# A change to a kernel

A Trainium2 kernel in raw Bass. Each change is traced through the code before it is run; then its result is given, and at the end why.

## The inputs

The reference program's inputs, by name, type and shape:

~~~text
x: float32 [1024, 512]
src: int32 [17408]
dst: int32 [17408]
L0_gnn_W_rel1: float32 [512, 512]
L0_gnn_b_rel1: float32 [512]
L0_gnn_W_root1: float32 [512, 512]
L0_gnn_W_lin1: float32 [512, 512]
L0_gnn_b_lin1: float32 [512]
L0_gnn_W_rel2: float32 [512, 512]
L0_gnn_b_rel2: float32 [512]
L0_gnn_W_root2: float32 [512, 512]
L0_gnn_W_lin2: float32 [512, 512]
L0_gnn_b_lin2: float32 [512]
L0_mix_ln1_s: float32 [2, 512]
L0_mix_ln1_b: float32 [2, 512]
L0_mix_Wq: float32 [2, 512, 512]
L0_mix_bq: float32 [2, 512]
L0_mix_Wk: float32 [2, 512, 512]
L0_mix_bk: float32 [2, 512]
L0_mix_Wv: float32 [2, 512, 512]
L0_mix_bv: float32 [2, 512]
L0_mix_Wo: float32 [2, 512, 512]
L0_mix_bo: float32 [2, 512]
L0_mix_proj: float32 [2, 256, 64]
L0_mix_ln2_s: float32 [2, 512]
L0_mix_ln2_b: float32 [2, 512]
L0_mix_W1: float32 [2, 512, 2048]
L0_mix_b1: float32 [2, 2048]
L0_mix_W2: float32 [2, 2048, 512]
L0_mix_b2: float32 [2, 512]
L0_ffn_router_w: float32 [512, 8]
L0_ffn_w1: float32 [8, 512, 32]
L0_ffn_b1: float32 [8, 32]
L0_ffn_w2: float32 [8, 32, 512]
L0_ffn_b2: float32 [8, 512]
L0_ffn_gamma: float32 [8, 512]
L0_ffn_beta: float32 [8, 512]
~~~

## The kernel

This version passes the check below. Parts that the changes do not touch are left out, as marked.

~~~python
import concourse.bass as bass
from concourse import mybir
from contextlib import ExitStack
N, D, P = 1024, 512, 128
NT, KT = N // P, D // P
H = 2
NH, DH, M = 8, 64, 256
MT = M // P
E_TOT = 2 * 8192 + 1024
EC = E_TOT // P
WIN, NW = 64, N // 64
FIXED, LOOPED = 8, 2
# ... lines 13 to 17 left out
EPS_LN, EPS_MOE, EPS_K = 1e-5, 1e-6, 1e-4
# ... lines 19 to 31 left out
STEPS = NH // 2 * (NT // 2)
# ... lines 33 to 40 left out
QK_ORDER = by_halves(("k",)) + by_halves(("q",))
# ... lines 42 to 59 left out
def ffn_sequence():
    yield from F0_ORDER[:KT]
    for kind, c in FFN_ORDER:
        for block in F0_ORDER[KT:] if (kind, c) == ("f", 0) else ffn_blocks(kind, c):
            yield block
            if block[0] != "n2" and window_behind(block) is not None:
                yield "win", window_behind(block)
def ffn_ring_a():
    return [block for block in ffn_sequence() if block[0] != "g"]
def query_ring():
    scored = [[("ddq", g, j) for j in range(2)] for g in range(STEPS)]
    turned = [[("tr", g, j) for j in range(2)] for g in range(STEPS)]
    return scored[0] + [job for g in range(1, STEPS) for job in scored[g] + turned[g - 1]] + turned[-1]
LATER_A = (
    QK_ORDER
    + query_ring()
    + [("o", h, k) for h in range(H) for k in range(KT)]
    + ffn_ring_a()
)
A_JOBS = [numbered(N1_ORDER + (XT_ORDER if L == 0 else []) + LATER_A) for L in range(LAYERS)]
A_OFF = [0, len(A_JOBS[0])]
def attention_order():
    for g in range(STEPS + 2):
        pair, s = divmod(g, NT // 2)
        if g < STEPS:
            yield "ddq", g
# ... lines 86 to 96 stand in the diff
    pair, s = divmod(g, NT // 2)
    return pair + 1, range(2 * s, 2 * s + 2)
def ring_v_attention():
    for what, g in attention_order():
        if what == "ddk":
# ... lines 102 to 108 stand in the diff
    + [("norm", 0), ("turned", 0), ("norm", 1)]
    + ddk_jobs(0, range(2)) + [("turned", 1)] + ddk_jobs(0, range(2, NT // 2))
    + [("norm", 2), ("turned", 2), ("norm", 3)]
    + list(ring_v_attention())
    + [("wo", t) for t in range(NT)]
    + [("g", c, t) for c in range(FC) for t in range(NT)]
)
NV = len(MIX_V)
def slot_user(n):
    if n < 7:
        return "a", ("ddq", STEPS - 1, 1)
    if n == 7:
        return "v", ("wo", NT - 1)
# ... lines 122 to 127 left out
NS = len(MIX_SPLIT)
# ... lines 129 to 155 left out
def build(nc, x, ends_c, wstream, cols, rows, projt, gcols, b1col, small, w2, ident_c, headmask_c,
          repl_c, iota_c, group_c, window_c, iota8_c, high_c, xt_d, adj_d, out):
    ctx = ExitStack()
    with ctx:
        sem = lambda name: ctx.enter_context(nc.semaphore(name))
        sb = lambda name, shape, dt=f32: ctx.enter_context(nc.sbuf_tensor(name, shape, dt))
        ident = sb("ident", [P, P])
        iota8 = sb("iota8", [P, 2 * EXP])
        high_rows = sb("high_rows", [3 * SET, 3])
        headmask = sb("headmask", [P, KT, NH])
        headmask_r = sb("headmask_r", [P, KT, NH], f32r)
        vsum = sb("vsum", [P, NH // 2, 2 * (DH + 1)])
# ... lines 168 to 170 left out
        ndiag = sb("ndiag", [P, 2, NT, NH])
# ... lines 172 to 178 left out
        kmax = sb("kmax", [P, NH // 2, 2, NT // 2])
        kmax1 = sb("kmax1", [P, NH // 2, 2])
        kall = sb("kall", [P, NH // 2, 2])
        nkall = sb("nkall", [P, NH // 2, 2])
        kbias = sb("kbias", [P, NH // 2, 2, NT])
        qmax = sb("qmax", [P, 2, 2, 2])
        qbias = sb("qbias", [P, 4, 2, 2])
        rden = sb("rden", [P, 2, 2, 2])
        eps_k = sb("eps_k", [P, 1])
# ... lines 188 to 195 left out
        KB = 1024
        offs, top = {}, (nc.sbuf_base + 31) // 32 * 32
        for name, size in [("slots", 64 * KB), ("stage", 8 * KB), ("xm", 16 * KB), ("ht", 32 * KB), ("q", 16 * KB),
                           ("k", 16 * KB), ("v", 16 * KB + 256), ("nat", 16 * KB), ("work", 8 * KB), ("rows", 6 * KB + 32),
                           ("ctx", 2 * KB + 32), ("proj", 2 * KB), ("hots", 14 * KB + 128)]:
# ... lines 201 to 204 left out
        at = lambda name, shape, dt, region, skip=0: nc.alloc_sbuf_tensor_at(name, shape, dt, offset=offs[region] + skip)
# ... lines 206 to 209 left out
        hT = at("ht_hi", [P, KT, N], f32r, "ht"), at("ht_lo", [P, KT, N], f32r, "ht", 16 * KB)
        kS = [at(f"k_part{j}", [P, NH // 2, N], f32r, region) for j, region in enumerate("qk")]
        qS = [at(f"q_part{j}", [P, NH // 2, N], f32r, "slots", 8 * KB + 32 * KB * j) for j in range(2)]
        V = at("v_sb", [P, NT, NH // 2, 2 * (DH + 1)], f32, "v")
        nat = at("nat", [P, NT, D], f32, "nat")
        nat1 = at("nat1", [P, NT, D], f32, "k")
        sq = at("sq", [P, 2, 512], f32, "work")
        sq_lo = at("sq_lo", [P, 2, 512], f32r, "work")
        sq_hi = at("sq_hi", [P, 2, 512], f32r, "work", 4 * KB)
        norm_rows = at("norm_rows", [NH, 512], f32, "rows")
        expk = [at(f"expk{n}", [P, 2, NT, M], f32, region) for n, region in enumerate(("nat", "ht"))]
        work = at("work", [P, 4, 512], f32, "work")
# ... lines 222 to 228 stand in the diff
        xt_lo = at("xt_lo", [P, KT, N], f32r, "nat")
        x_again = [at(f"x_again{h}", [P, NT // 2, D], f32, "slots", 24 * KB + 32 * KB * h) for h in range(2)]
        adj = at("adj", [P, NT, N], f32, "q")
        Pr = at("p_hi", [P, NT, D], f32r, "v"), at("p_lo", [P, NT, D], f32r, "v", 16 * KB)
        hot_key = at("hot_key", [P, FIXED, 512], bf16, "hots")
        hot_low = at("hot_low", [P, FIXED, P], bf16, "hots", 8 * KB)
        more_key = at("more_key", [P, LOOPED, 512], bf16, "hots", 10 * KB)
        more_low = at("more_low", [P, LOOPED, P], bf16, "hots", 12 * KB)
        key = at("key", [P, FIELD + LOOPED + FIXED], f32, "hots", 12 * KB + 512)
        low_src = at("low_src", [P, FIELD + LOOPED + FIXED], f16, "hots", 13 * KB + 576)
        key_win = at("key_win", [P, FIXED], f32, "hots", 14 * KB + 96)
        low_win = at("low_win", [P, FIXED], f16, "hots", 14 * KB + 64)
        iota = at("iota", [P, 512], f16, "rows", 4 * KB)
        adj_win = [at("adj_win0", [P, NT, WIN], f32, "ctx"), at("adj_win1", [P, NT, WIN], f32, "proj")]
# ... lines 243 to 251 left out
        h1 = at("h1", [P, 2, N], f32, "q")
# ... lines 253 to 263 left out
        router_r = at("router_r", [P, KT, 2 * EXP], f32r, "ctx")
        logit = at("logit", [P, NT, EXP], f32, "ctx", 256)
        best = at("best", [P, NT, 8], f32, "ctx", 512)
        besti = at("besti", [P, NT, 8], u32, "ctx", 768)
        bestf = at("bestf", [P, NT, 8], f32, "ctx", 1024)
        gated = at("gated", [P, 2, NT, EXP], f32, "ctx", 1280)
        gated_hi = at("gated_hi", [P, NT, EXP], f32r, "ctx", 1792)
        hm = [at(f"hm{k}", [P, 2, N], f32, "v", 8 * KB * k) for k in range(2)]
        hotT = at("hot_t", [3 * SET, N], f32r, "nat")
        hot = at("hot", [P, NT, 3 * SET], f32, "nat", 4 * KB)
        logit2 = at("logit2", [P, NT, 2 * EXP], f32, "nat", 7 * KB)
        logit_t = at("logit_t", [2 * EXP, N], f32, "nat", 8 * KB)
        zz = [at(f"z{q}", [P, HALF_NT, D], f32, "slots", 16 * KB + 32 * KB * q) for q in range(2)]
        weighted = [at(f"weighted{n}", [P, 2, D], f32, "slots", 8 * KB + 4 * KB * (n % 2) + 32 * KB * (n // 2)) for n in range(4)]
        psA = ctx.enter_context(nc.psum_tensor("ps_a", [P, BANKS, 512], f32))
        psV = ctx.enter_context(nc.psum_tensor("ps_v", [P, BANKS, 512], f32))
        a_full, a_empty = sem("a_full"), sem("a_empty")
        v_full, v_empty = sem("v_full"), sem("v_empty")
        consts_in, col_in, par_in, ends_in, iota_in, ident_in, again_in = (sem(s) for s in
            ("consts_in", "col_in", "par_in", "ends_in", "iota_in", "ident_in", "again_in"))
        x_in = [sem("x_in0"), sem("x_in1")]
        rstd_x_ready = sem("rstd_x_ready")
        xt_stored, xt_in, xt_high = sem("xt_stored"), sem("xt_in"), sem("xt_high")
        w_in = [sem("w_in0"), sem("w_in1")]
        w_split = sem("w_split")
        staged, split = sem("staged"), sem("split")
        sq_high, sq_split, sq_summed, mask_ready = sem("sq_high"), sem("sq_split"), sem("sq_summed"), sem("mask_ready")
        sq_ready, hi_ready, proj_split = sem("sq_ready"), sem("hi_ready"), sem("proj_split")
        normed = sem("normed")
# ... lines 293 to 298 stand in the diff
        p_chain = sem("p_chain")
        hot_ready = sem("hot_ready")
        span_ready, span_all, bounds_ready = sem("span_ready"), sem("span_all"), sem("bounds_ready")
        more_ready = [sem(f"more_ready{w}") for w in range(NW)]
        more_used = [sem(f"more_used{w}") for w in range(NW)]
        most_ready, most_all, most_loaded = sem("most_ready"), sem("most_all"), sem("most_loaded")
        adj_stored, adj_in = [sem("adj_stored0"), sem("adj_stored1")], [sem("adj_in0"), sem("adj_in1")]
        gate_in, gate_exp = sem("gate_in"), sem("gate_exp")
        hots_ready, stored = sem("hots_ready"), sem("stored")
        rows_in, small_in, small_ready = sem("rows_in"), sem("small_in"), sem("small_ready")
        turn_high, squared = sem("turn_high"), sem("squared")
        square_eps, square_root, scale_ready = sem("square_eps"), sem("square_root"), sem("scale_ready")
        pair_summed, summed, last_added, last_summed = (sem(s) for s in ("pair_summed", "summed", "last_added", "last_summed"))
        w_high, high, p_high = sem("w_high"), sem("high"), sem("p_high")
        held = sem("held")
        stats_done, x_normed, nkall_done = sem("stats_done"), sem("x_normed"), sem("nkall_done")
        qmax_done, rden_done, ends_done = sem("qmax_done"), sem("rden_done"), sem("ends_done")
# ... lines 316 to 332 left out
        def nodes(t):
            return slice(t * P, (t + 1) * P)
        def half(h):
            return slice(h * 512, (h + 1) * 512)
# ... lines 337 to 343 left out
        def taken_v(engine, *name):
            engine.wait_ge(v_empty, done(TV + TAIL_V[name]))
        block = ctx.enter_context(nc.Block())
        @block.sync
        def _(sp):
            for t in range(1, NT, 2):
                sp.dma_start(nat[:, t, :], x[t * P:(t + 1) * P, :]).then_inc(x_in[t // 4], 16)
                if t == 3:
                    sp.dma_start(ident[:], ident_c).then_inc(ident_in, 16)
# ... lines 353 to 383 left out
        def _(pe):
# ... lines 385 to 395 left out
            def bank_v(i, base=0):
                pe.wait_ge(v_empty, base + free(i))
# ... lines 398 to 413 left out
            def mix_layer(L):
                MIX_A, a0, v0, s0 = A_JOBS[L], A_OFF[L], L * NV, L * NS
                def bank(ring, name):
                    return bank_a(MIX_A[name], a0) if ring == "a" else bank_v(MIX_V[name], v0)
                def written_a(name):
                    pe.wait_ge(a_empty, a0 + done(MIX_A[name]))
                def written_v(name):
                    pe.wait_ge(v_empty, v0 + done(MIX_V[name]))
# ... lines 422 to 440 left out
                def sum_squares(n):
# ... lines 442 to 446 left out
                    pe.wait_ge(sq_split, L * len(QK_ORDER) + (n + 1))
# ... lines 448 to 450 left out
                    last.then_inc(*((v_full, 1) if m == KT - 1 else (sq_summed, 1)))
                def turn_norms(quarter):
# ... lines 453 to 458 left out
                    last.then_inc(v_full, 1)
                def scores(source, pair, s, banks, full):
                    for n in range(2):
                        for part_, i in ((0, 0), (0, 1), (1, 0)):
                            for j in range(2):
                                head = slice(DH * j, DH * (j + 1))
                                last = nc.tensor.matmul(banks[j][:, M * n:M * (n + 1)],
                                                        source[part_][head, pair, nodes(2 * s + n)], proj_r[i][head, :],
# ... lines 467 to 469 left out
                def ddk(pair, tiles=range(NT // 2)):
                    for s in tiles:
                        scores(kS, pair, s, [bank("v", ("ddk", pair, s, j)) for j in range(2)], v_full)
                def count_window(block):
# ... lines 474 to 477 left out
                    ps = bank("a", ("win", n))
# ... lines 479 to 487 left out
                    nc.tensor.matmul(ps, hot_low[:, FIXED - 1, :], hot_key[:, FIXED - 1, :], start=False,
                                     stop=True).then_inc(a_full, 1)
# ... lines 490 to 493 left out
                for t in range(NT):
                    need_split(("n1", t // 4, KT - 1))
                    into_nat(slot, hT, t, bank("v", ("v", t))).then_inc(v_full, 1)
# ... lines 497 to 503 left out
                for i, name in enumerate(QK_ORDER):
                    which, m, h = name
                    slot = weight_slot(which)
                    into_t(slot, hT, m, h, bank("a", name)).then_inc(a_full, 1)
# ... lines 508 to 517 left out
                sum_squares(len(QK_ORDER) - 1)
                for what, g in attention_order():
                    pair, s = divmod(g, NT // 2)
                    if what == "ddk":
                        ddk(*ddk_ahead(g))
                        if g == 0:
                            turn_norms(3)
                    elif what == "ddq":
                        if s == 0:
                            written_a(("q", pair, H - 1))
                        scores(qS, pair, s, [bank("a", ("ddq", g, j)) for j in range(2)], a_full)
                    elif what == "tr":
                        for j in range(2):
# ... lines 531 to 562 stand in the diff
                        turn(bank("a", ("o", h, k)), [V[:, 4 * h + n, k, 1:1 + P] for n in range(4)], a_full)
                slot = weight_slot("o")
                for t in range(NT):
                    written_a(("o", t // 4, KT - 1))
                    into_nat(slot, hT, t, bank("v", ("wo", t))).then_inc(v_full, 1)
                    if t == NT - 3:
                        for name in F0_ORDER[:KT]:
                            turn_normed(name)
                for kind, c in FFN_ORDER:
                    slot = weight_slot((kind, c))
                    if kind == "f":
                        for name in by_halves(("f", c)) if c else F0_ORDER[KT:]:
                            if name[0] == "n2":
                                turn_normed(name)
                                continue
                            _, _, m, h = name
                            need_split(("n2", h, KT - 1))
                            into_t(slot, hT, m, h, bank("a", name)).then_inc(a_full, 1)
                            count_window(name)
                    else:
                        need_split(("f", c, KT - 1, H - 1))
                        for t in range(NT):
                            into_nat(slot, fT[c % 2], t, bank("v", ("g", c, t))).then_inc(v_full, 1)
# ... lines 586 to 592 left out
            for t in range(NT):
                into_nat(slot_of(0), hT, t, bank_v(GV + t)).then_inc(v_full, 1)
            def turn_experts_input(h):
                pe.wait_ge(normed, NORM_M + HALF_NT * (h + 1))
                for k in range(KT):
                    turn(bank_a(TA + TAIL_A["turn", h, k]), [Xf[h][:, n, nodes(k)] for n in range(HALF_NT)], a_full)
            def tail_bank(*name):
                return bank_v(TV + TAIL_V[name])
            def lin(t):
# ... lines 602 to 605 left out
                for k in range(KT):
                    last = mm3(ps, part(hT, k, nodes(t % HALF_NT)), weight(2, k), False, k == KT - 1)
                last.then_inc(v_full, 1)
            x0 = SLOTS - 1
            w1 = [w[:, x0, 0:2, :].rearrange("p a b -> p (a b)").rearrange("p (k n) -> p k n", k=KT) for w in (Whi, Wlo)]
            def hidden(h):
                for m in range(2):
                    ps = bank_a(TA + TAIL_A["hidden", h, m])
                    for k in range(KT):
                        last = mm3(ps, part(w1, k, nodes(m)), part(xfT[h], k, slice(0, 512)), k == 0, k == KT - 1)
                    last.then_inc(a_full, 1)
            def route(h):
# ... lines 618 to 623 left out
                last.then_inc(a_full, 1)
            def turn_logits(h):
# ... lines 626 to 630 left out
                last.then_inc(v_full, 1)
            def turn_hots(h):
# ... lines 633 to 636 left out
                last.then_inc(v_full, 1)
            def rows_of(q, count=2 * EXP):
                return slice(SET * q, SET * q + count)
            def spread_hots(h):
                taken_v(pe, "hot", h)
                for _, q, m, _ in masks(h):
                    nc.tensor.matmul(tail_bank("mask", q, m, h), repl_r[rows_of(q, EXP), nodes(m)],
                                     hotT[rows_of(q, EXP), half(h)], start=True, stop=True).then_inc(v_full, 1)
            def second_layer(q, t):
# ... lines 646 to 649 left out
                nc.tensor.matmul(ps, hotT[rows_of(q), nodes(t)], small_r[rows_of(q), 0, :], start=False,
                                 stop=True).then_inc(v_full, 1)
            def pick_scales(t):
                nc.tensor.matmul(tail_bank("beta", t), hotT[rows_of(2, 3 * EXP), nodes(t)], small_r[rows_of(2, 3 * EXP), 0, :],
                                 start=True, stop=True).then_inc(v_full, 1)
                for q in range(2):
                    nc.tensor.matmul(tail_bank("gamma", q, t), hotT[rows_of(q), nodes(t)], small_r[rows_of(q), 1, :],
                                     start=True, stop=True).then_inc(v_full, 1)
            largest = [None]
            for L in range(LAYERS):
# ... lines 660 to 666 left out
                def conv(h, m):
                    if (h, m) != (0, 1):
                        root_part(h, m, range(KT - 1), True)
                    if (h, m) == (0, 0):
                        root_part(0, 1, range(KT - 1), True)
                        pe.wait_ge(v_empty, L * NT + done(GV + NT - 1))
# ... lines 673 to 688 left out
                    root_part(h, m, [KT - 1], False).then_inc(a_full, 1)
# ... lines 690 to 692 left out
                if L < LAYERS - 1:
# ... lines 694 to 696 left out
                    for h in range(H):
                        pe.wait_ge(split, L * 16 + done(SP_G + KT * (h + 1) - 1))
                        for m in range(KT):
                            into_t(slot_of(2), hT, m, h, bank_a(GA + 8 + h * KT + m, L * 16)).then_inc(a_full, 1)
                    pe.wait_ge(w_split, (W_GNN + GNN_SLOTS + 1) * PIECES)
                    for t in range(NT):
                        if t % 4 == 0:
                            pe.wait_ge(split, L * 16 + done(SP_G + 11 + t))
                        into_nat(slot_of(0), hT, t, bank_v(GV + NT + t, L * NT)).then_inc(v_full, 1)
# ... lines 706 to 745 left out
        def _(act):
# ... lines 747 to 750 left out
            def evacuate(i, n, base_a, base_s, func, own_wait=False, **how):
                act.wait_ge(a_full, base_a + (i + 1))
# ... lines 753 to 755 left out
                nc.scalar.activation(work[:, n % 4, :], psA[:, i % BANKS, :], func, **how).then_inc(a_empty, 1)
# ... lines 757 to 768 left out
            def mix_layer(L):
                MIX_A, a0, s0, v0 = A_JOBS[L], A_OFF[L], L * NS, L * NV
# ... lines 771 to 784 left out
                if L == 0:
                    for name in XT_ORDER:
                        _, h, k = name
                        act.wait_ge(a_full, a0 + (MIX_A[name] + 1))
# ... lines 789 to 791 left out
                def exp_k(pair, first, last):
                    act.wait_ge(kbias_ready, L * (NH // 2) + (pair + 1))
                    for n in range(first, last):
                        j, t = divmod(n, NT)
                        nc.scalar.activation(expk[pair % 2][:, j, t, :], expk[pair % 2][:, j, t, :], ACT.Exp, scale=DN,
                                             bias=kbias[:, pair, j, t:t + 1]).then_inc(expk_done, 1)
                for n, name in enumerate(QK_ORDER):
# ... lines 799 to 801 left out
                    act.wait_ge(a_full, a0 + (i + 1))
                    if n >= 2:
                        if (n - 1) % KT:
                            act.wait_ge(sq_summed, L * 12 + (n - 1 - (n - 1) // KT))
                        else:
                            act.wait_ge(v_full, v0 + (MIX_V[("norm", (n - 2) // KT)] + 1))
# ... lines 808 to 813 left out
                def take_turned(g):
                    for j in range(2):
                        i = MIX_A[("tr", g, j)]
                        act.wait_ge(a_full, a0 + (i + 1))
                        if g:
                            act.wait_ge(v_full, v0 + (MIX_V[("at", g - 1, j)] + 1))
                        nc.scalar.activation(work[:, 2 + j, :], psA[:, i % BANKS, :], ACT.Identity,
                                             bias=eps_k[:]).then_inc(a_empty, 1)
                act.wait_ge(vsum_added, 1)
                for g in range(STEPS):
                    pair, s = divmod(g, NT // 2)
                    for j in range(2):
                        i = MIX_A[("ddq", g, j)]
                        act.wait_ge(qbias_ready, L * 2 * STEPS + (2 * g + j + 1))
                        if g:
                            act.wait_ge(a_full, a0 + (MIX_A[("tr", g - 1, j)] + 1))
# ... lines 830 to 841 left out
                for h in range(H):
                    for k in range(KT):
                        i = MIX_A[("o", h, k)]
                        act.wait_ge(a_full, a0 + (i + 1))
                        nc.scalar.activation(hT[0][:, k, half(h)], psA[:, i % BANKS, :], ACT.Copy).then_inc(o_high, 1)
                act.wait_ge(v_empty, v0 + done(MIX_V[("wo", 0)]))
                act.dma_start(iota[:], iota_c.partition_broadcast(P)).then_inc(iota_in, 16)
                def take_window(n):
                    w, i = L * (NW // LAYERS) + n, MIX_A[("win", n)]
                    act.wait_ge(a_full, a0 + (i + 1))
# ... lines 852 to 855 left out
                    act.wait_ge(a_empty, a0 + done(i))
                    act.dma_start(adj_d[:, :, w * WIN:(w + 1) * WIN], adj_win[w % 2][:]).then_inc(adj_stored[w % 2], 16)
                def high_part(block):
# ... lines 859 to 862 left out
                    act.wait_ge(*((a_full, a0 + (MIX_A[user] + 1)) if ring == "a" else (v_full, v0 + (MIX_V[user] + 1))))
# ... lines 864 to 867 left out
                def begin_next_layer():
                    act.wait_ge(rows_used, L + 1)
                    act.wait_ge(v_empty, (L + 1) * NV + 1)
# ... lines 871 to 879 left out
                for name in ffn_sequence():
                    if name[0] == "g":
                        if name == ("g", FC - 1, 0) and L < LAYERS - 1:
                            act.wait_ge(a_empty, A_OFF[L] + done(MIX_A[("f", FC - 1, KT - 1, H - 1)]))
# ... lines 884 to 903 left out
            act.wait_ge(v_full, V_BASE - NT)
# ... lines 905 to 908 left out
            act.wait_ge(v_full, V_BASE)
# ... lines 910 to 918 left out
            def high_turned(h):
                for k in range(KT):
                    i = TA + TAIL_A["turn", h, k]
                    act.wait_ge(a_full, i + 1)
                    nc.scalar.activation(xfT[h][0][:, k, :], psA[:, i % BANKS, :], ACT.Copy).then_inc(turn_high, 1)
            def take_logits(h):
                i = TA + TAIL_A["route", h]
                act.wait_ge(a_full, i + 1)
# ... lines 927 to 931 left out
            def take_hots(h):
                i = TV + TAIL_V["hot", h]
                act.wait_ge(v_full, i + 1)
                act.wait_ge(v_empty, done(i - 1))
                nc.scalar.activation(hotT[:, half(h)], psV[0:3 * SET, i % BANKS, :], ACT.Copy).then_inc(v_empty, 1)
            def take_hidden(h):
                for m in range(2):
                    i = TA + TAIL_A["hidden", h, m]
                    act.wait_ge(a_full, i + 1)
# ... lines 941 to 973 left out
        def _(pool):
            nc.gpsimd.memset(nhalf[:], -0.5).then_inc(p_chain, 1)
            pool.wait_ge(p_chain, 1)
            nc.gpsimd.memset(eps_k[:], EPS_K).then_inc(vsum_added, 1)
# ... lines 978 to 980 left out
            def low_weight(s, slot):
                for j in range(PIECES):
                    whole = slice(2 * j, 2 * j + 2)
# ... lines 984 to 986 left out
            def split_weight(s, slot, pieces=range(PIECES)):
                for j in pieces:
                    whole = slice(2 * j, 2 * j + 2)
# ... lines 990 to 995 left out
            def inverse_deviation(base, n, columns, eps=EPS_LN):
                pool.wait_ge(var_ready, base + (n + 1))
                hold(pool)
                nc.gpsimd.tensor_scalar(vare[:, columns], mv[:, columns, 1], eps, None, ALU.add).then_inc(eps_added, 1)
                pool.wait_ge(eps_added, base + (n + 1))
                nc.gpsimd.tensor_tensor(rstd[:, columns], vare[:, columns], nhalf[:, columns], ALU.pow).then_inc(rstd_ready, 1)
            def both_halves(base, n, eps=EPS_LN):
                for h in range(H):
                    inverse_deviation(base, n + h, slice(4 * h, 4 * h + 4), eps)
            def first_deviation(h):
                columns = slice(4 * h, 4 * h + 4)
                pool.wait_ge(var_ready, h + 1)
                hold(pool)
                nc.gpsimd.tensor_scalar(vare[:, columns], mv[:, columns, 1], 1.0 + EPS_LN, EPS_LN * EPS_LN, ALU.mult,
                                        ALU.add).then_inc(eps_added, 1)
# ... lines 1011 to 1014 left out
            nc.gpsimd.tensor_scalar(rstd_x[:], mv[:, 0:NT, 1], EPS_LN, None, ALU.add).then_inc(p_chain, 1)
# ... lines 1016 to 1026 left out
            def mix_layer(L):
                MIX_A, a0, v0 = A_JOBS[L], A_OFF[L], L * NV
                w_base = L * MIX_SLOTS
                def load(n, last_user):
                    ring, name = last_user
                    if ring == "a":
                        pool.wait_ge(a_full, a0 + (MIX_A[name] + 1))
                    else:
                        pool.wait_ge(v_full, v0 + (MIX_V[name] + 1))
                    split_weight(w_base + n, slot_number(n))
                for t in range(1, NT):
                    pool.wait_ge(v_empty, v0 + done(MIX_V[("v", t)]))
                    if t > 1:
                        pool.wait_ge(vsum_added, L * (NT - 1) + t)
                    nc.gpsimd.tensor_tensor(vsum[:], V[:, 0, :, :] if t == 1 else vsum[:], V[:, t, :, :],
                                            ALU.add).then_inc(vsum_added, 1)
                for pair in range(NH // 2):
                    pool.wait_ge(kmax_ready, L * (NH // 2) + (pair + 1))
# ... lines 1045 to 1050 stand in the diff
                        nc.gpsimd.partition_all_reduce(block_all[:].rearrange("p a b -> p (a b)"),
                                                       block_p[:].rearrange("p a b -> p (a b)"), P, RMAX).then_inc(span_all, 1)
                load(4, ("a", QK_ORDER[-1]))
                both_halves(L * 4, LN_MIX)
                if L < LAYERS - 1:
                    both_halves(L * 4, LN_MIX + 2)
            for L in range(LAYERS):
                mix_layer(L)
            pool.wait_ge(most_ready, 1)
            nc.gpsimd.partition_all_reduce(most[:], most_p[:], P, RMAX).then_inc(most_all, 1)
            pool.wait_ge(again_in, 16 * NT)
            pool.wait_ge(v_empty, done(V_BASE - 1))
            for t in range(NT):
                nc.gpsimd.tensor_tensor(Xm[:, t, :], Xm[:, t, :], x_again[t // 4][:, t % 4, :], ALU.add).then_inc(x_added, 1)
            pool.wait_ge(v_full, GV + NT)
# ... lines 1066 to 1068 left out
            pool.wait_ge(a_full, GA + 8)
            split_weight(W_GNN + 5, 1)
            pool.wait_ge(a_full, GA + 16)
            split_weight(W_GNN + 6, 2)
            both_halves(0, LN_M)
            def scale(t, first, last):
                columns = slice(2 * t + first, 2 * t + last)
                pool.wait_ge(squared, 2 * t + last)
                nc.gpsimd.tensor_scalar(square_mean[:, columns], square_mean[:, columns], EPS_MOE, None,
                                        ALU.add).then_inc(square_eps, last - first)
# ... lines 1079 to 1084 left out
            def add_pair(t):
                taken_v(pool, "gamma", 1, t)
                both = weighted[t % 4]
                nc.gpsimd.tensor_tensor(both[:, 0, :], both[:, 0, :], both[:, 1, :], ALU.add).then_inc(pair_summed, 1)
            def add_experts(t):
                pool.wait_ge(pair_summed, t + 1)
                nc.gpsimd.tensor_tensor(Xm[:, t, :], Xm[:, t, :], weighted[t % 4][:, 0, :], ALU.add).then_inc(summed, 1)
# ... lines 1092 to 1104 left out
        def _(dve):
            dve.sem_inc(v_empty, BANKS)
# ... lines 1107 to 1125 left out
            def split_block(n, base, hi, lo, after=None):
                dve.wait_ge(a_empty, after)
                nc.vector.tensor_copy(hi, work[:, n % 4, :]).then_inc(high, 1)
                dve.wait_ge(high, base + (n + 1))
                nc.vector.tensor_tensor(lo, work[:, n % 4, :], hi.bitcast(f32), ALU.subtract).then_inc(split, 1)
# ... lines 1131 to 1150 left out
            def mix_layer(L):
                MIX_A, a0, v0, s0 = A_JOBS[L], A_OFF[L], L * NV, L * NS
                def job(*name):
                    i = MIX_V[name]
                    dve.wait_ge(v_full, v0 + (i + 1))
                    return psV[:, i % BANKS, :]
# ... lines 1157 to 1176 left out
                for t in range(NT):
                    ps = job("v", t)
                    nc.vector.tensor_tensor(V[:, t, :, 1:1 + P], ps.rearrange("p (h d) -> p h d", d=P),
                                            rows_sb[:, 0, :].rearrange("p (h d) -> p h d", d=P), ALU.add).then_inc(v_empty, 1)
# ... lines 1181 to 1188 left out
                def split_squares(n):
                    dve.wait_ge(sq_ready, L * len(QK_ORDER) + (n + 1))
                    nc.vector.tensor_copy(sq_hi[:, n % 2, :], sq[:, n % 2, :]).then_inc(sq_high, 1)
                    dve.wait_ge(sq_high, L * len(QK_ORDER) + (n + 1))
                    nc.vector.tensor_tensor(sq_lo[:, n % 2, :], sq[:, n % 2, :], sq_hi[:, n % 2, :].bitcast(f32),
                                            ALU.subtract).then_inc(sq_split, 1)
                def take_norms(quarter):
                    ps = job("norm", quarter)
                    nc.vector.tensor_scalar(norm_rows[:], ps[0:NH, :], -0.5 * DN * DN, None, ALU.mult).then_inc(v_empty, 1)
                def take_turned(quarter):
                    is_q, h = divmod(quarter, H)
                    ps = job("turned", quarter)
                    nc.vector.tensor_copy(ndiag[:, 1 - is_q, 4 * h:4 * h + 4, :],
                                          ps[:, 0:4 * NH].rearrange("p (t j) -> p t j", j=NH)).then_inc(v_empty, 1)
                def low_parts(n):
# ... lines 1204 to 1206 left out
                    dve.wait_ge(hi_ready, L * len(QK_ORDER) + (n + 1))
# ... lines 1208 to 1211 left out
                def ddk(pair, tiles=range(NT // 2)):
                    for s in tiles:
                        for j in range(2):
                            ps = job("ddk", pair, s, j)
                            nc.vector.tensor_scalar(expk[pair % 2][:, j, 2 * s:2 * s + 2, :],
                                                    ps.rearrange("p (t m) -> p t m", m=M), 1.0, -3.0e38, ALU.mult, ALU.max,
                                                    accum_out=kmax[:, pair, j, s:s + 1]).then_inc(v_empty, 1)
                    if NT // 2 - 1 not in tiles:
                        return
                    dve.wait_ge(v_empty, v0 + done(MIX_V[("ddk", pair, NT // 2 - 1, 1)]))
                    nc.vector.tensor_reduce(kmax1[:, pair, :], kmax[:, pair, :, :], axis=AX.X,
                                            op=ALU.max).then_inc(kmax_ready, 1)
                def k_bias(pair):
                    dve.wait_ge(kall_ready, L * (NH // 2) + (pair + 1))
                    nc.vector.tensor_scalar(nkall[:, pair, :], kall[:, pair, :], -DN, None, ALU.mult).then_inc(nkall_done, 1)
                    dve.wait_ge(nkall_done, L * (NH // 2) + (pair + 1))
                    for j in range(2):
                        last = nc.vector.tensor_scalar(kbias[:, pair, j, :], ndiag[:, 1, :, 2 * pair + j],
                                                       nkall[:, pair, j:j + 1], None, ALU.add)
                    last.then_inc(kbias_ready, 1)
                for n in range(len(QK_ORDER)):
# ... lines 1233 to 1253 left out
                def keys():
# ... lines 1255 to 1257 left out
                    then(nc.vector.scalar_tensor_tensor(out=key[:, 0:EC], in0=block_p[:, 0, :], scalar=float(7 * WIN),
                                                        in1=key[:, 0:EC], op0=ALU.mult, op1=ALU.add))
                    then(nc.vector.tensor_scalar(part_i[:], ends_i[:, 0, :], 7, None, ALU.arith_shift_right))
                    then(nc.vector.tensor_copy(part_f[:], part_i[:]))
                    then(nc.vector.scalar_tensor_tensor(out=key[:, 0:EC], in0=part_f[:], scalar=float(WIN), in1=key[:, 0:EC],
                                                        op0=ALU.mult, op1=ALU.add))
                    then(nc.vector.tensor_scalar(part_i[:], ends_i[:, 0, :], P - 1, None, ALU.bitwise_and))
                    then(nc.vector.tensor_copy(low_src[:, 0:EC], part_i[:]))
                def bounds():
# ... lines 1267 to 1274 left out
                    then(nc.vector.tensor_scalar(first_, span[:, 0:1], -1.0, float(EC), ALU.mult, ALU.add))
                    then(nc.vector.tensor_scalar(end_, first_, float(FIXED + 1), None, ALU.add))
                    then(nc.vector.tensor_tensor(end_, end_, span[:, 1:2], ALU.max))
                    then(nc.vector.tensor_scalar(packed_, first_, float(256 - 65536), float((FIELD - FIXED) * 65536), ALU.mult, ALU.add))
                    then(nc.vector.tensor_tensor(packed_, packed_, end_, ALU.add))
                    nc.vector.tensor_copy(bound_i[:], packed_).then_inc(bounds_ready, 1)
                for what, g in attention_order():
                    pair, s = divmod(g, NT // 2)
                    if what == "ddk":
                        ddk(*ddk_ahead(g))
                        if g == 0:
                            take_turned(3)
                        continue
                    if what == "tr":
# ... lines 1289 to 1300 stand in the diff
                                                    axis=AX.X, op=ALU.max).then_inc(qmax_done, 1)
                            dve.wait_ge(qmax_done, L * 2 * STEPS + (2 * g + j + 1))
                            nc.vector.scalar_tensor_tensor(out=qbias[:, g % 4, j, :], in0=qmax[:, g % 2, j, :], scalar=-DN,
                                                           in1=ndiag[:, 0, 2 * s:2 * s + 2, 2 * pair + j], op0=ALU.mult,
# ... lines 1305 to 1313 stand in the diff
                        k_bias(pair + 1)
                    if what == "at" and g < NT:
                        nc.vector.tensor_tensor(Xm[:, g, :], Xm[:, g, :], rows_sb[:, 2, :], ALU.add)
                for h in range(H):
                    for k in range(KT):
                        dve.wait_ge(o_high, L * H * KT + h * KT + k + 1)
                        nc.vector.tensor_tensor(hT[1][:, k, half(h)], psA[:, MIX_A[("o", h, k)] % BANKS, :],
                                                hT[0][:, k, half(h)].bitcast(f32), ALU.subtract).then_inc(a_empty, 1)
                def onto_residual(name, t):
                    ps = job(*name)
                    nc.vector.tensor_tensor(Xm[:, t, :], ps, Xm[:, t, :], ALU.add).then_inc(v_empty, 1)
                def final_residual(name, t, n):
                    onto_residual(name, t)
                    dve.wait_ge(v_empty, v0 + done(MIX_V[name]))
# ... lines 1328 to 1330 left out
                def one_hots(block):
# ... lines 1332 to 1335 left out
                    if part == 0:
# ... lines 1337 to 1340 left out
                        if n:
                            dve.wait_ge(a_full, a0 + (MIX_A[("win", n - 1)] + 1))
                        bounds_of[0] = window_bounds(dve, w)
                        first = bounds_of[0][0]
                        nc.vector.tensor_scalar(key_win[:], key[:, bass.ds(first, FIXED)], float(-8 * WIN * w), None, ALU.add)
                        then(nc.vector.tensor_copy(low_win[:], low_src[:, bass.ds(first, FIXED)]))
                        nc.vector.tensor_tensor(hot_low[:], iota[:, 0:P].unsqueeze(1).to_broadcast([P, FIXED, P]),
                                                low_win[:].unsqueeze(2).to_broadcast([P, FIXED, P]), ALU.is_equal)
                    elif part < 3:
# ... lines 1350 to 1353 left out
                    else:
                        first, end, offset = bounds_of[0]
                        with dve.Fori(first + FIXED, end, LOOPED) as c:
                            dve.wait_ge(more_used[w], c + offset)
                            nc.vector.tensor_tensor(more_low[:], iota[:, 0:P].unsqueeze(1).to_broadcast([P, LOOPED, P]),
                                                    low_src[:, bass.ds(c, LOOPED)].unsqueeze(2).to_broadcast([P, LOOPED, P]),
                                                    ALU.is_equal)
                            for i in range(LOOPED):
                                last = nc.vector.tensor_scalar(more_key[:, i, :], iota[:], key[:, bass.ds(c + i, 1)],
                                                               float(-8 * WIN * w), ALU.subtract, ALU.is_equal)
                            last.then_inc(more_ready[w], LOOPED)
                def low_part(block):
# ... lines 1366 to 1368 left out
                    s, whole = L * MIX_SLOTS + n, slice(2 * j, 2 * j + 2)
# ... lines 1370 to 1381 left out
                for kind, c in FFN_ORDER:
# ... lines 1383 to 1390 left out
                    else:
                        if c:
                            dve.wait_ge(v_empty, v0 + done(MIX_V[("g", c - 1, NT - 1)]))
# ... lines 1394 to 1417 left out
            def take_p(t, i, base, p_base):
                dve.wait_ge(v_full, base + (i + 1))
# ... lines 1420 to 1422 left out
                nc.vector.tensor_tensor(Pr[1][:, t, :], psV[:, i % BANKS, :], Pr[0][:, t, :].bitcast(f32),
                                        ALU.subtract).then_inc(v_empty, 1)
# ... lines 1425 to 1429 left out
            def split_stage(stage_):
                for h in range(H):
                    dve.wait_ge(a_full, GA + 8 * stage_ + KT * (h + 1))
# ... lines 1433 to 1439 left out
            def tail_job(*name):
                i = TV + TAIL_V[name]
                dve.wait_ge(v_full, i + 1)
# ... lines 1443 to 1451 left out
            def onto_graph(t):
                ps = tail_job("lin", t)
                nc.vector.scalar_tensor_tensor(out=Xm[:, t, :], in0=ps, scalar=0.0, in1=Xm[:, t, :], op0=ALU.max,
                                               op1=ALU.add).then_inc(v_empty, 1)
# ... lines 1456 to 1465 left out
            def prepare_experts():
# ... lines 1467 to 1488 left out
                nc.vector.scalar_tensor_tensor(out=small_r[:], in0=small_r[:].bitcast(f32), scalar=high_rows[:, 0:1],
                                               in1=small_sb[:], op0=ALU.mult, op1=ALU.add).then_inc(small_ready, 1)
            def choose(h):
                tiles = slice(HALF_NT * h, HALF_NT * (h + 1))
                ps = tail_job("logits", h)
                nc.vector.tensor_copy(logit2[:, tiles, :], ps[:, 0:HALF_NT * 2 * EXP].rearrange("p (t e) -> p t e", e=2 * EXP)).then_inc(v_empty, 1)
# ... lines 1495 to 1522 left out
            def mask_hidden(h):
                taken_a(dve, "hidden", h, 1)
                for _, q, m, _ in masks(h):
                    nc.vector.tensor_tensor(hm[q][:, m, half(h)], tail_job("mask", q, m, h), h1[:, m, half(h)],
                                            ALU.mult).then_inc(v_empty, 1)
            def add_z(q, t):
                h, n = divmod(t, HALF_NT)
                nc.vector.tensor_tensor(zz[q][:, n, :], tail_job("z", q, t), Xf[h][:, n, :], ALU.add).then_inc(v_empty, 1)
            def weigh(q, t):
# ... lines 1532 to 1534 left out
                nc.vector.scalar_tensor_tensor(out=weighted[t % 4][:, q, :], in0=zz[q][:, t % HALF_NT, :],
                                               scalar=gscale[:, column], in1=ps, op0=ALU.mult, op1=ALU.mult).then_inc(v_empty, 1)
            def add_shift(t):
                nc.vector.tensor_tensor(Xm[:, t, :], tail_job("beta", t), Xm[:, t, :], ALU.add).then_inc(v_empty, 1)
# ... lines 1539 to 1545 left out
            dve.wait_ge(a_full, TA + KT)
# ... lines 1547 to 1584 left out
            for q in range(2):
# ... lines 1586 to 1589 left out
                nc.vector.tensor_tensor(Xm[:, last, :], weighted[last % 4][:, q, :], Xm[:, last, :],
                                        ALU.add).then_inc(last_summed if q else last_added, 1)
# ... lines 1592 to 1657 left out
~~~

## The check

Each version is built for the chip and then run in the instruction-level simulator with its race detector on. The run must end, and the outputs must be finite and agree with the reference within bounds. A version can fail by a data race, a semaphore race, a deadlock, NaN or inf, wrong values, a read of memory that it has not written, or a refusal by the build. The simulator fills memory that was never written with NaN and refuses most reads of bytes that still belong to an earlier tile. The race detector takes semaphore waits and drains, with what follows from them, as order. Queue order serves between TensorE's matmuls and transposes, except in the row-tile case below; on another engine it does not order a compute instruction's write after an earlier compute instruction's read, whatever the distance. It also counts as data races, when nothing orders them, two engines on one PSUM bank and 32-partition quadrant, reads included; two matmuls from different row tiles of one tiling mode into one bank and quadrant; and two Pool instructions in which different Q7 cores both read or both write the same 16 partitions, the cores being counted from each operand's start partition. A wait on an engine's compute instruction covers its earlier compute instructions. Most reads of SBUF or PSUM bytes last written under another tensor's name are refused, padding included.

## Change 1, to the kernel above

~~~diff
--- before.py
+++ after.py
@@ -86,11 +86,13 @@
             if s < 2 and pair + 1 < NH // 2:
                 yield "ddk", g
         if s == 2 and g < STEPS:
-            yield "ctx", pair
+            yield "turn_ctx", pair
         if 1 <= g <= STEPS:
             yield "tr", g - 1
         if g >= 2:
             yield "at", g - 2
+        if s == 1 and g < STEPS:
+            yield "ctx", pair
 def ddk_jobs(pair, tiles=range(NT // 2)):
     return [("ddk", pair, s, j) for s in tiles for j in range(2)]
 def ddk_ahead(g):
@@ -102,7 +104,9 @@
             yield from ddk_jobs(*ddk_ahead(g))
             if g == 0:
                 yield "turned", 3
-        elif what in ("ctx", "at"):
+        elif what in ("ctx", "turn_ctx"):
+            yield what, g
+        elif what == "at":
             yield from ((what, g, j) for j in range(2))
 MIX_V = numbered(
     [("v", t) for t in range(NT)]
@@ -222,7 +226,10 @@
         rows_sb = at("rows_sb", [P, 3, D], f32, "rows")
         proj_sb = at("proj_sb", [P, M], f32, "ctx")
         proj_r = at("proj_hi", [P, M], f32r, "proj"), at("proj_lo", [P, M], f32r, "proj", KB)
-        ctx_sb = at("ctx_sb", [P, 2, 2, MT, DH + 1], f32, "ctx")
+        ctx_sb = at("ctx_sb", [P, 2, MT, 2, DH + 1], f32, "ctx")
+        ctx_t = at("ctx_t", [P, M], f32, "ht", 16 * KB)
+        k_part = at("k_part", [P, NT // 2, M], f32, "ht", 18 * KB)
+        k_sum = at("k_sum", [P, 2, M], f32, "ht", 22 * KB)
         fT = [(at("f0_hi", [P, KT, N], f32r, "q"), at("f0_lo", [P, KT, N], f32r, "k")),
               (at("f1_hi", [P, KT, N], f32r, "v"), at("f1_lo", [P, KT, N], f32r, "v", 16 * KB))]
         xt_hi = [at(f"xt_hi{n}", [P, KT // 2, N], f32r, "slots", 24 * KB + 32 * KB * n) for n in range(2)]
@@ -293,6 +300,7 @@
         var_ready, eps_added, rstd_ready = sem("var_ready"), sem("eps_added"), sem("rstd_ready")
         kmax_ready, kall_ready, kbias_ready = sem("kmax_ready"), sem("kall_ready"), sem("kbias_ready")
         expk_done, vsum_added = sem("expk_done"), sem("vsum_added")
+        k_parts, k_summed = sem("k_parts"), sem("k_summed")
         qbias_ready = sem("qbias_ready")
         rows_used, row_added, x_added, o_high = sem("rows_used"), sem("row_added"), sem("x_added"), sem("o_high")
         v_chain = sem("v_chain")
@@ -531,32 +539,42 @@
                             written_a(("ddq", g, j))
                             turn(bank("a", ("tr", g, j)), [work[:, j, M * n + m * P:M * n + (m + 1) * P]
                                                            for m in range(MT) for n in range(2)], a_full)
+                    elif what == "ctx":
+                        ps = bank("v", ("ctx", g))
+                        pe.wait_ge(expk_done, L * NH * NT + (2 * g + 2) * NT)
+                        if g == 0:
+                            pe.wait_ge(vsum_added, L * (NT - 1) + NT)
+                        for t in range(NT):
+                            for j in range(2):
+                                head = slice(DH * j, DH * (j + 1))
+                                nc.tensor.matmul(ps[head, 0:M], V[:, t, g, 1 + DH * j:1 + DH * (j + 1)],
+                                                 expk[g % 2][:, j, t, :], start=t == 0, stop=False)
+                        nc.tensor.matmul(ps[:, 0:M], vsum[:, g, 1:1 + P], eps_k[:].to_broadcast([P, M]), start=False,
+                                         stop=True).then_inc(v_full, 1)
+                    elif what == "turn_ctx":
+                        ps = bank("v", ("turn_ctx", g))
+                        written_v(("ctx", g))
+                        for m in range(MT):
+                            nc.tensor.transpose(ps[:, nodes(m)], ctx_t[:, nodes(m)], ident[:])
+                        pe.wait_ge(k_summed, L * NH + 2 * g + 2)
+                        for m in range(MT):
+                            for j in range(2):
+                                last = nc.tensor.matmul(ps[:, M + 2 * m + j:M + 2 * m + j + 1], k_sum[:, j, nodes(m)],
+                                                        V[:, 0, 0, 0:1], start=True, stop=True)
+                        last.then_inc(v_full, 1)
                     else:
                         for j in range(2):
                             ps = bank("v", (what, g, j))
-                            if what == "ctx":
-                                pe.wait_ge(expk_done, L * NH * NT + (2 * g + j + 1) * NT)
-                                if g == 0 and j == 0:
-                                    pe.wait_ge(vsum_added, L * (NT - 1) + NT)
+                            if s == 0:
+                                written_v(("turn_ctx", pair))
+                            written_a(("tr", g, j))
+                            for n in range(2):
                                 for m in range(MT):
-                                    context = ps[:, 2 * m * (DH + 1):2 * (m + 1) * (DH + 1)]
-                                    for t in range(NT):
-                                        nc.tensor.matmul(context, expk[g % 2][:, j, t, nodes(m)], V[:, t, g, :],
-                                                         start=t == 0, stop=False)
-                                    last = nc.tensor.matmul(context, eps_k[:].to_broadcast([P, P]), vsum[:, g, :],
-                                                            start=False, stop=True)
-                                last.then_inc(v_full, 1)
-                            else:
-                                if s == 0:
-                                    written_v(("ctx", pair, j))
-                                written_a(("tr", g, j))
-                                for n in range(2):
-                                    for m in range(MT):
-                                        last = nc.tensor.matmul(ps[:, n * (DH + 1):(n + 1) * (DH + 1)],
-                                                                work[:, 2 + j, nodes(2 * m + n)],
-                                                                ctx_sb[:, pair % 2, j, m, :],
-                                                                start=m == 0, stop=m == MT - 1)
-                                last.then_inc(v_full, 1)
+                                    last = nc.tensor.matmul(ps[:, n * (DH + 1):(n + 1) * (DH + 1)],
+                                                            work[:, 2 + j, nodes(2 * m + n)],
+                                                            ctx_sb[:, pair % 2, m, j, :],
+                                                            start=m == 0, stop=m == MT - 1)
+                            last.then_inc(v_full, 1)
                 written_v(("at", STEPS - 1, 1))
                 for h in range(H):
                     for k in range(KT):
@@ -1045,6 +1063,19 @@
                     hold(pool)
                     nc.gpsimd.partition_all_reduce(kall[:, pair, :], kmax1[:, pair, :], P, RMAX).then_inc(kall_ready, 1)
                     if pair == 0:
+                        pool.wait_ge(a_full, a0 + (MIX_A[QK_ORDER[-1]] + 1))
+                    for j in range(2):
+                        done_ = 2 * (L * NH + 2 * pair + j)
+                        pool.wait_ge(expk_done, (L * NH + 2 * pair + j + 1) * NT)
+                        nc.gpsimd.tensor_tensor(k_part[:], expk[pair % 2][:, j, 0:NT // 2, :], expk[pair % 2][:, j, NT // 2:, :],
+                                                ALU.add).then_inc(k_parts, 1)
+                        pool.wait_ge(k_parts, done_ + 1)
+                        nc.gpsimd.tensor_tensor(k_part[:, 0:2, :], k_part[:, 0:2, :], k_part[:, 2:4, :],
+                                                ALU.add).then_inc(k_parts, 1)
+                        pool.wait_ge(k_parts, done_ + 2)
+                        nc.gpsimd.tensor_tensor(k_sum[:, j, :], k_part[:, 0, :], k_part[:, 1, :], ALU.add).then_inc(k_summed, 1)
+                        pool.wait_ge(k_summed, L * NH + 2 * pair + j + 1)
+                    if pair == 1:
                         load(3, ("a", QK_ORDER[-1]))
                     if pair == 1 and L == 0:
                         pool.wait_ge(span_ready, 1)
@@ -1289,12 +1320,17 @@
                         continue
                     if what == "ctx" and L == 0 and g < 3:
                         (blocks, keys, bounds)[g]()
+                    if what == "ctx":
+                        nc.vector.tensor_copy(ctx_t[:], job("ctx", g)[:, 0:M]).then_inc(v_empty, 1)
+                        continue
+                    if what == "turn_ctx":
+                        ps = job("turn_ctx", g)
+                        nc.vector.tensor_copy(ctx_sb[:, g % 2, :, :, 0:DH], ps[:, 0:M].rearrange("p (m j d) -> p m j d", m=MT, j=2))
+                        nc.vector.tensor_scalar(ctx_sb[:, g % 2, :, :, DH], ps[:, M:M + 2 * MT].rearrange("p (m j) -> p m j", m=MT),
+                                                float(N * EPS_K), None, ALU.add).then_inc(v_empty, 1)
+                        continue
                     for j in range(2):
-                        if what == "ctx":
-                            ps = job("ctx", g, j)
-                            nc.vector.tensor_copy(ctx_sb[:, g % 2, j, :, :],
-                                                  ps[:, 0:2 * MT * (DH + 1)].rearrange("p (m i d) -> p m i d", m=MT, i=2)[:, :, j, :]).then_inc(v_empty, 1)
-                        elif what == "ddq":
+                        if what == "ddq":
                             i = MIX_A[("ddq", g, j)]
                             dve.wait_ge(a_full, a0 + (i + 1))
                             nc.vector.tensor_reduce(qmax[:, g % 2, j, :], psA[:, i % BANKS, :].rearrange("p (t m) -> p t m", m=M),
@@ -1305,9 +1341,9 @@
                                                            op1=ALU.add).then_inc(qbias_ready, 1)
                         else:
                             ps = job("at", g, j)[:, 0:2 * (DH + 1)].rearrange("p (t d) -> p t d", t=2)
-                            nc.vector.reciprocal(rden[:, g % 2, j, :], ps[:, :, DH * j]).then_inc(rden_done, 1)
+                            nc.vector.reciprocal(rden[:, g % 2, j, :], ps[:, :, DH]).then_inc(rden_done, 1)
                             dve.wait_ge(rden_done, L * 2 * STEPS + (2 * g + j + 1))
-                            nc.vector.tensor_tensor(V[:, 2 * s:2 * s + 2, pair, 1 + DH * j:1 + DH * (j + 1)], ps[:, :, 1 - j:1 - j + DH],
+                            nc.vector.tensor_tensor(V[:, 2 * s:2 * s + 2, pair, 1 + DH * j:1 + DH * (j + 1)], ps[:, :, 0:DH],
                                                     rden[:, g % 2, j, :].unsqueeze(2).to_broadcast([P, 2, DH]),
                                                     ALU.mult).then_inc(v_empty, 1)
                     if what == "ddq" and s == 2 and pair + 1 < NH // 2:
~~~

### Trace

**Step 1. The hunks in order.**
- `attention_order`: "ctx" moves to the end of the step with s == 1, and "turn_ctx" takes its old place at s == 2.
- `ring_v_attention`: one psV job each for "ctx" and "turn_ctx", in place of two "ctx" jobs.
- Tensors: `ctx_sb` becomes [P,2,MT,2,65]. `ctx_t` (ht+16K, 1 KiB), `k_part` (ht+18K, 4 KiB) and `k_sum` (ht+22K, 2 KiB) are new.
- Semaphores: `k_parts` and `k_summed` are new.
- PE: the context is computed transposed, turned, and given denominators from `k_sum`. "at" reads the new layout.
- Pool: three adds per head, and `load(3)` moves from pair 0 to pair 1.
- DVE: `ctx_t` copy, two writes of `ctx_sb`, and new "at" columns.

**Step 2. Order and ring size.** STEPS = 16.
- g=1 gives ddq1, ddk1, tr0, ctx0. g=2 gives ddq2, turn_ctx0, tr1, at0.
- g=5 gives ddq5, ddk5, tr4, at3, ctx1. g=6 gives turn_ctx1, then tr5 and at4.
- g=13 gives ctx3, g=14 gives turn_ctx3. At g=17, s is 1 but `g < STEPS` stops a fifth context.
- The psV ring had 4·2 context jobs and now has 4+4, so NV and every later bank and base stay the same.
- PE and DVE walk the same generator, so `v_full` and `v_empty` keep job order.

**Step 3. Context matmuls.** The stationary `V[:, t, g, 1 + DH * j:1 + DH * (j + 1)]` is [128,64] and the moving `expk[g % 2][:, j, t, :]` is [128,256]. The output is partitions 0–63 or 64–127, 256 fp32, inside one bank.
- Does the start of j=1 at t=0 wipe j=0? The Trainium skill's PSUM page gives the cleared region as the bank times the written quadrants. j=0 writes quadrants 0–1 and j=1 writes 2–3, so the groups are independent.
- The closing matmul with `vsum[:, g, 1:1 + P]` and start=False meets set bits on all 128 partitions and columns 0–255, so it adds.
- Rows are full height everywhere here, so no two row tiles meet.

**Step 4. Turning and layout.** `ctx_t` has partition 64j+d and column feature. After transposing block m, column 128m+64j+d holds head j, dimension d. DVE's `"p (m j d) -> p m j d"` gives d = 64 and fills `ctx_sb[:, g % 2, :, :, 0:DH]`; column 64 comes from ps[:, 256:260].
- The start=True column matmuls clear bits, not the transposed data, and nothing accumulates there afterwards.
- "at" reads [m, j, :] and puts its denominator at `ps[:, :, DH]` for both heads, with values in 0:DH. These indices agree.
- `ctx_sb` is 2·2·2·65·4 = 2080 bytes, the same as the region of 2 KiB + 32.

**Step 5. Denominator.** Is `V[:, 0, 0, 0:1]` a one? The removed code took head 0's denominator from column 0 of each pair's V row, so it is. "at" writes only columns from 1 on, so it survives. Old epsilon: EPS_K · Σ of the `vsum` ones = EPS_K·1024, which equals `float(N * EPS_K)`.
- `k_part` adds tiles 0–3 to 4–7, then 0–1 to 2–3, then the last two: all eight tiles, and the matmul sums the partitions.

**Step 6. Pool counts.** L=0, pair 0, j=0: done_=0, waits 1 and 2, k_summed 1. j=1: done_=2, waits 3 and 4, k_summed 2. Pair 3, j=1: done_=14, k_summed 8. L=1 begins at done_=16. PE waits `L * NH + 2 * g + 2`: 2 for pair 0 and 8 for pair 3. Each dependent Pool step has a wait, and the wait on `k_summed` stands before `k_part` is rewritten. Only Pool increments either semaphore.

**Step 7. Can Pool overwrite `k_sum` while PE reads it?** Pair p+1's write needs `expk_done` for pair p+1. DVE does `k_bias(pair + 1)` on ddq 4p+2, before its own turn_ctx(p) job, so `k_bias` gives no order. ACT exponentiates after kbias(p+1). In iteration 4p+2 ACT's body first passes `act.wait_ge(a_full, a0 + (MIX_A[("tr", g - 1, j)] + 1))`. PE issues tr(4p+1) after turn_ctx(p), and matmuls complete in program order. The chain PE → ACT → `expk_done` → Pool therefore covers it, wherever in that iteration the exponentials sit.

**Step 8. Reuse of ht and expk.**
- First `k_part` write: `a_full` of QK_ORDER[-1] covers every PE read of hT, including the earlier V projection.
- First `ctx_t` write: DVE has taken PE jobs later than those reads. The next `ctx_t` write follows DVE's turn_ctx job, so the transposes are finished.
- Pool reads `expk[0]` for pair 0, and DVE rewrites it at ddk4. DVE passed turn_ctx(0) at g=2, whose PE part waited for k_summed 2. Pair 1 against ddk8 goes the same way through turn_ctx(1) at g=6.
- After attention, ACT and DVE write hT. PE's "o" jobs follow at(15), hence turn_ctx(3) and k_summed 8.
- The three buffers end at ht+24K and do not overlap one another or expk[1] (0–16K). Tensors of lines 243–251 are left out, so whether any shares this half is not shown.

**Step 9. Does the earlier "ctx" make a cycle?** PE at g=5 waits for expk_done 64. ACT's iteration 5 needs ddq5, tr4 and, if tr4 is taken there, at3, all issued before ctx1. The same holds at g=1 with tr0. The exact iterations of `exp_k` are left out. If they end by s == 1 nothing closes a cycle; an exponential after the ddq wait of s == 2 would.
- Pool: kall(1) now follows k_sum(0), which needs pair 0's exponentials. ctx0 needs those before DVE reaches k_bias(1) at g=2, and k_sum never waits on its own pair's turn_ctx. No cycle.
- `load(3)` is only later, and still stands before `load(4)`. `span_ready` comes from DVE's ctx0 work, earlier than pair 1 needs it.

**Step 10. Operand rules and neighbours.** Pool touches SBUF only. DVE's operations have one PSUM input each. The `ctx_sb` copy carries no increment, but the tensor_scalar behind it does and covers it. `eps_k` broadcast is a step-0 moving read of SBUF; the transposes are fp32 throughout. `load(3)` now stands directly before the block all-reduce, on different buffers. `ctx_t`, `k_sum` and `k_part` are each fully written under their own names before being read.

**Step 11. Weighing.** No printed line yields a fault. The riskiest new access is Pool's rewrite of `k_sum` against PE's denominator matmuls, closed by ACT's wait on tr(g-1) ahead of the exponentials. What remains is the unseen placement of `exp_k` and the unseen tensors around ht. The forecast is a pass.

Verdict before the run: it passes the check (chance of passing: 77 in 100).

### Result

The version passed the check. It also gave the right result on a Trainium2 chip.

## Why change 1 passed

A near version failed with a data race:

~~~text
RaceCondition: Single-core race (core 0)
WRITE(k_part_75) without proper synchronization with prior op READ(ht_lo_54) which is PE instruction #430, but this WRITE is only synchronized with PE instructions through #408.
Prior Instruction I-761 :  PE Matmult out=[dt.float32@ps_a_set+1536:[[2048, 128], [1, 512]]] in=[dt.float32r@ht_lo_54_set+512:[[4096, 128], [1, 512]], dt.float32r@w_hi_49_set+384:[[8192, 128], [1, 128]]] start_tensor_calc=False stop_tensor_calc=False tile_size=(128, 128) tile_position=(0, 0) 
[cut]
~~~

From that version to this one:

~~~diff
--- before.py
+++ after.py
@@ -1063,4 +1063,6 @@
                     hold(pool)
                     nc.gpsimd.partition_all_reduce(kall[:, pair, :], kmax1[:, pair, :], P, RMAX).then_inc(kall_ready, 1)
+                    if pair == 0:
+                        pool.wait_ge(a_full, a0 + (MIX_A[QK_ORDER[-1]] + 1))
                     for j in range(2):
                         done_ = 2 * (L * NH + 2 * pair + j)
~~~

The easiest place to break is the start of `k_part`. It sits at `"ht", 18 * KB`, inside `ht_lo`, which PE still streams for the last Q/K blocks while DVE, ACT and Pool already work on pair 0's keys. Pool's wait on `expk_done` reaches back only to older PE work.

The near version lacked only `if pair == 0:` with `pool.wait_ge(a_full, a0 + (MIX_A[QK_ORDER[-1]] + 1))`. Its message names the pair: WRITE `k_part` against READ `ht_lo` by PE instruction #430, with the write ordered only through #408. The read covers fp32 elements 512 to 1023 of `ht_lo`, bytes 2048 to 4095, so ht+18K to ht+20K: the first 2 KiB of `k_part`.

With the wait, Pool starts after the last block of `QK_ORDER`. The TensorE page says that matmuls complete in program order, so this increment covers the earlier `ht_lo` reads too. Later pairs follow in Pool's own sequence.

The deciding rule is that a write must be ordered after earlier reads of the same bytes, whatever tensor name they carry. The message and the stated check give it. The near version was not run on a chip according to what is printed; there the old matmul could read sums in place of `ht_lo`.

The trace in hindsight. The forecast was right. Step 8 decided it: `a_full` of `QK_ORDER[-1]` ahead of the first `k_part` write, which is the very wait the near version lacked. Step 11 ranks the `k_sum` rewrite as riskiest, while the demonstrated weak point is the `k_part` write; both were closed on the page. One number in step 9 is false: at g=5 the context job is pair 1, so in layer 0 PE waits for `expk_done` (2·1+2)·8 = 32, not 64, which is pair 3's count at g=13. The order argued there does not rest on it.

Step 9 left the exact trips of `exp_k` open, and step 8 the tensors of the left-out lines; steps 7 and 10 also touch left-out text (the ACT loop body, the block all-reduce buffers). The pass shows no deadlock and no reported race from these. The chip run shows only that its result was right.

To carry over. When a new scratch buffer is placed over a region that TensorE still reads, check that its first writer is ordered after the last of those matmuls; a wait on newer data from another engine may reach back only to older matmuls.
